# A change to a kernel

A Trainium2 kernel in Tile. Each change is traced through the code before it is run; then its result is given, and at the end why.

## The kernel

This version passes the check below. Parts that the changes do not touch are left out, as marked.

~~~python
from contextlib import ExitStack
import numpy as np
import concourse.bass as bass
import concourse.tile as tile
from concourse import mybir
from concourse._compat import with_exitstack
from concourse.masks import make_causal_mask, make_identity
F32 = mybir.dt.float32
BF16 = mybir.dt.bfloat16
AF = mybir.ActivationFunctionType
ALU = mybir.AluOpType
AX = mybir.AxisListType
ENG = mybir.EngineType
PSUM = bass.MemoryType.PSUM
P = 128
B = 2
L = 1024
D = 128
NT = B * L // P
TPB = L // P
EPS = 1e-5
class Ctx:
    def __init__(self, ctx, tc, dram):
        nc = tc.nc
        self.nc, self.tc, self.dram = nc, tc, dram
        self.const = ctx.enter_context(tc.tile_pool(name="const", bufs=1))
        self.small = ctx.enter_context(tc.tile_pool(name="small", bufs=4))
        self.x = self.const.tile([P, NT, D], F32, name="x_res")
        self.ident = self.const.tile([P, P], F32, name="ident")
        make_identity(nc, self.ident)
        self.eps = self.const.tile([P, 1], F32, name="eps")
        nc.vector.memset(self.eps, EPS)
    def load(self, name, src, shape, eng=None, pool=None):
        t = (pool or self.const).tile(shape, F32, name=name)
        (eng or self.nc.sync).dma_start(out=t, in_=src)
        return t
def layernorm(g, src, dst, nt):
    nc = g.nc
    st = g.small.tile([P, nt, 6], F32, name="ln_st")
    mv = g.small.tile([P, nt, 2], F32, name="ln_mv")
    for t in range(nt):
        nc.vector.bn_stats(st[:, t, :], src[:, t, :])
        nc.vector.bn_aggr(mv[:, t, :], st[:, t, :])
    rs = g.small.tile([P, nt], F32, name="ln_rs")
    nc.scalar.activation(rs, mv[:, :, 1], AF.Sqrt, bias=g.eps)
    nc.vector.reciprocal(rs, rs)
    for t in range(nt):
        nc.vector.tensor_scalar(
            dst[:, t, :], src[:, t, :], mv[:, t, 0:1], rs[:, t : t + 1], ALU.subtract, ALU.mult
        )
def transpose4(g, ps, src):
    for t in range(4):
        g.nc.tensor.transpose(ps[:, t, :], src[:, t, :], g.ident)
def latent_attention(g, w):
    nc, tc = g.nc, g.tc
    C, J, LD = 4, 4, 32
    with ExitStack() as es:
        pool = lambda name, bufs, **kw: es.enter_context(tc.tile_pool(name=name, bufs=bufs, **kw))
        big = pool("a0_big", 1)
        wc = big.tile([P, 16 * LD], F32, name="a0_wc")
        wvo = big.tile([P, C, D], F32, name="a0_wvo")
        qT = big.tile([P, C, B * L], F32, name="a0_qT")
        latT = big.tile([P, B * L], F32, name="a0_latT")
        lat = big.tile([P, NT, LD], F32, name="a0_lat")
        mask = big.tile([P, P], BF16, name="a0_mask")
        identb = big.tile([P, P], BF16, name="a0_identb")
        nc.vector.tensor_copy(identb, g.ident)
        with tc.tile_pool(name="a0_mk", bufs=1) as mk:
            maskf = mk.tile([P, P], F32, name="a0_maskf")
            make_causal_mask(nc, maskf, mask_val=-3.0e38)
            nc.vector.tensor_copy(mask, maskf)
        addm = big.tile([P, C, P], BF16, name="a0_addm")
        ones = big.tile([P, C, LD], F32, name="a0_ones")
        nc.vector.memset(ones, 0.0)
        pick = big.tile([P, C, P], F32, name="a0_pick")
        nc.vector.memset(pick, 0.0)
        for c in range(C):
            nc.vector.memset(ones[:, c, c::C], 1.0)
            for j in range(J):
                q = slice(32 * j, 32 * j + 32)
                first = 32 * j + 3 * c
                hot = g.small.tile([P, 1], F32, name="a0_hot")
# ... lines 83 to 87 left out
        with tc.tile_pool(name="a0_prep", bufs=1) as prep, tc.tile_pool(name="a0_pp", bufs=6, space=PSUM) as pp:
# ... lines 89 to 91 left out
            wk4 = prep.tile([P, J, LD], F32, name="a0_wk4")
            for j in range(J):
                nc.gpsimd.tensor_copy(wk4[:, j, :], w["wkd"])
            psw = pp.tile([P, 512], F32, name="a0_ps")
# ... lines 96 to 100 left out
            psv = pp.tile([P, C, D], F32, name="a0_ps")
# ... lines 102 to 107 left out
            for n in range(4):
                cols = bass.ts(n, 512)
                u = prep.tile([P, 4, D], F32, name="a0_u", bufs=2)
                uT = prep.tile([P, 512], F32, name="a0_uT", bufs=2)
                layernorm(g, g.x[:, 4 * n : 4 * n + 4, :], u, 4)
                pt = pp.tile([P, 4, P], F32, name="a0_ps")
                transpose4(g, pt, u)
                nc.vector.tensor_copy(uT, pt.rearrange("p a b -> p (a b)"))
                pl = pp.tile([P, 512], F32, name="a0_ps")
                nc.tensor.matmul(pl, wk4.rearrange("p a b -> p (a b)"), uT, start=True, stop=True)
                nc.scalar.copy(latT[:, cols], pl)
                plt = pp.tile([P, 4, LD], F32, name="a0_ps")
# ... lines 120 to 124 left out
                for c in range(C):
                    pq = pp.tile([P, 512], F32, name="a0_ps")
# ... lines 127 to 131 left out
        seq = pool("a0_seq", 1)
        work = pool("a0_work", 2)
        def row_maxima(b, ps):
            nm = seq.tile([P, 2, TPB, C * J], F32, name="a0_nm")
            for i in range(TPB):
                q = bass.ds(b * L + i * P, P)
                nk = (i + 1) * P
                for c in range(C):
                    for half, n0 in enumerate(range(0, nk, 512)):
                        n = min(nk - n0, 512)
                        s = ps.tile([P, J, 512], F32, name="a0_s")
# ... lines 143 to 160 left out
            terms = seq.tile([P, TPB, P], BF16, name="a0_terms")
            nc.gpsimd.memset(terms, 0.0)
            rest = nm[:, 0].rearrange("p i (c j) -> p i j c", c=C)
            for t in range(3):
                part = terms.rearrange("p i (j r) -> p i j r", j=J)[:, :, :, t : 3 * C : 3]
                nc.vector.tensor_copy(part, rest)
                if t < 2:
                    left = seq.tile([P, TPB, J, C], F32, name=f"a0_left{t}")
                    nc.vector.tensor_sub(left, rest, part)
                    rest = left
            pt = ps.tile([P, TPB, P], BF16, name="a0_mt")
            for i in range(TPB):
                nc.tensor.transpose(pt[:, i, :], terms[:, i, :], identb)
            nmT = seq.tile([P, L], BF16, name="a0_nmT", bufs=2)
            nc.vector.tensor_copy(nmT, pt.rearrange("p a b -> p (a b)"))
            return nmT
        def attend(b, nmT, ps, ps_o):
            for half in range(2):
                kbs = list(range(4 * half + 4))
                dT = ps_o.tile([P, 512], F32, name="a0_dT")
                oU = work.tile([P, C, 512], F32, name="a0_oU")
                oTs = {}
                def exponentials(c, kb):
                    off = max(kb * P - half * 512, 0)
                    q0 = b * L + half * 512 + off
                    n = 512 - off
                    ss = [ps.tile([P, 2, 512], F32, name="a0_st") for _ in range(2)]
                    for j in range(J):
                        quad = slice(32 * j, 32 * j + 32)
                        nc.tensor.matmul(
                            ss[j // 2][:, j % 2, off:],
                            latT[quad, b * L + kb * P : b * L + kb * P + P],
                            qT[quad, c, q0 : q0 + n],
                            start=True,
                            stop=False,
                        )
                    for j in range(J):
                        quad = slice(32 * j, 32 * j + 32)
                        nc.tensor.matmul(
                            ss[j // 2][:, j % 2, off:],
                            addm[quad, c, :],
                            nmT[quad, half * 512 + off : half * 512 + 512],
                            start=False,
                            stop=True,
                        )
                    pTs = []
                    for s in ss:
                        pT = work.tile([P, 2, 512], F32, name="a0_pT", bufs=6)
                        nc.scalar.activation(pT[:, :, off:], s[:, :, off:], AF.Exp)
                        if kb * P >= half * 512:
                            diag = pT[:, :, off : off + P]
                            nc.gpsimd.affine_select(
                                out=diag,
                                in_=diag,
                                pattern=[[0, 2], [1, P]],
                                compare_op=ALU.is_ge,
                                fill=0.0,
                                base=0,
                                channel_multiplier=-1,
                            )
                        pTs.append(pT)
                    return pTs, off
                def weigh(c, kb, pTs, off):
                    if kb == 0:
                        oTs[c] = ps_o.tile([P, 512], F32, name="a0_oT")
                    for j in range(J):
                        nc.tensor.matmul(
                            oTs[c][32 * j : 32 * j + 32, off:],
                            lat[:, b * TPB + kb, :],
                            pTs[j // 2][:, j % 2, off:],
                            start=(kb == 0),
                            stop=(kb == kbs[-1]),
                        )
                    for j in range(J):
                        nc.tensor.matmul(
                            dT[32 * j : 32 * j + 32, off:],
                            ones[:, c, :],
                            pTs[j // 2][:, j % 2, off:],
                            start=(c == 0 and kb == 0),
                            stop=(c == C - 1 and kb == kbs[-1]),
                        )
                    if kb == kbs[-1]:
                        nc.vector.tensor_copy(oU[:, c, :], oTs.pop(c))
# ... lines 244 to 250 left out
                rec = work.tile([P, 512], F32, name="a0_rec")
                nc.vector.reciprocal(rec, dT)
                oT = work.tile([P, C, 512], F32, name="a0_on")
                for c in range(C):
                    rr = ps.tile([P, 2, 512], F32, name="a0_st")
                    nc.tensor.matmul(rr[:, 0, :], pick[:, c, :], rec, start=True, stop=True)
                    nc.vector.tensor_mul(oT[:, c, :], oU[:, c, :], rr[:, 0, :])
                for i in range(4):
                    pf = ps.tile([P, 2, 512], F32, name="a0_st")
# ... lines 260 to 266 left out
        with tc.tile_pool(name="a0_ps_a", bufs=2, space=PSUM) as ps:
            for b in range(B):
                nmTs.append(row_maxima(b, _Tagged(ps, "a0_s")))
        with (
            tc.tile_pool(name="a0_ps_b", bufs=3, space=PSUM) as ps,
            tc.tile_pool(name="a0_ps_o", bufs=1, space=PSUM) as ps_o,
# ... lines 273 to 275 left out
class _Tagged:
    def __init__(self, pool, tag):
        self.pool, self.tag = pool, tag
    def tile(self, *args, **kw):
        return self.pool.tile(*args, tag=self.tag, **kw)
def _spikes(y):
    beta, one = np.float32(0.9), np.float32(1.0)
    mem, count = np.float32(0.0), 0
    for _ in range(5):
        reset = one if mem - one > 0 else np.float32(0.0)
        mem = beta * mem + y - reset * one
        count += int(mem - one > 0)
    return count
def _fires_from(count):
    low, high = (int(np.float32(v).view(np.int32)) for v in (0.0, 2.0))
    while high - low > 1:
        mid = (low + high) // 2
        if _spikes(np.int32(mid).view(np.float32)) >= count:
            high = mid
        else:
            low = mid
    return float(np.int32(high).view(np.float32))
SPIKES_AT = [_fires_from(count) for count in range(1, 6)]
def spiking_ffn(g, w):
    nc, tc = g.nc, g.tc
    FC = 4
    with ExitStack() as es:
        pool = lambda name, bufs, **kw: es.enter_context(tc.tile_pool(name=name, bufs=bufs, **kw))
        work = pool("f0_work", 2)
# ... lines 305 to 307 left out
        for n in range(4):
            xs = g.x[:, 4 * n : 4 * n + 4, :]
            u = work.tile([P, 4, D], F32, name="f0_u")
            layernorm(g, xs, u, 4)
            pt = ps_t.tile([P, 4, P], F32, name="f0_pt")
            transpose4(g, pt, u)
            uT = work.tile([P, 512], F32, name="f0_uT")
            nc.scalar.copy(uT, pt.rearrange("p a b -> p (a b)"))
            hT = work.tile([P, FC, 512], F32, name="f0_hT")
            for fc in range(FC):
                ph = ps_h.tile([P, 512], F32, name="f0_ph")
                nc.tensor.matmul(ph, w["wfcT"][:, bass.ts(fc, P)], uT, start=True, stop=True)
                r = work.tile([P, 512], F32, name="f0_r")
                nc.scalar.activation(r, ph, AF.Relu)
                nc.gpsimd.tensor_mul(hT[:, fc, :], r, r)
            py = ps_y.tile([P, 4, D], F32, name="f0_py")
# ... lines 324 to 328 left out
            cnt = work.tile([P, 512], F32, name="f0_cnt")
            yv = py.rearrange("p a b -> p (a b)")
            nc.vector.tensor_scalar(cnt, yv, SPIKES_AT[0], None, ALU.is_ge)
            for level in SPIKES_AT[1:]:
                c2 = work.tile([P, 512], F32, name="f0_cnt")
# ... lines 334 to 337 left out
def state_space(g, w):
    nc, tc = g.nc, g.tc
    EB, R, S, N, CH = 2, 4, 4, 16, 512
    with ExitStack() as es:
        pool = lambda name, bufs, **kw: es.enter_context(tc.tile_pool(name=name, bufs=bufs, **kw))
        one = pool("s_one", 1)
        seq = pool("s_seq", 1)
        work = pool("s_work", 2)
        ps = pool("s_ps", 8, space=PSUM)
        def bank(name):
            return ps.tile([P, CH], F32, name=name, tag="s_bank")
        negA = one.tile([P, EB * R * S], F32, name="s_negA")
        nc.scalar.activation(negA, w["A_logT"], AF.Exp)
        nc.vector.tensor_scalar(negA, negA, -1.0, None, ALU.mult)
        pick = one.tile([P, S, N, 8], F32, name="s_pick")
        fold = one.tile([P, S, 32], F32, name="s_fold")
        nc.vector.memset(fold, 0.0)
        byrow = one.tile([P, 8], F32, name="s_byrow")
# ... lines 356 to 364 left out
        inw = one.tile([P, 4, 2 * P], F32, name="s_inw")
        nc.gpsimd.tensor_mul(inw, w["conv_row"], w["in_wT"].unsqueeze(1).to_broadcast([P, 4, 2 * P]))
        def project(lhs, rows=P):
            pm = bank("s_pm")
            for k, (a, r) in enumerate(lhs):
                nc.tensor.matmul(pm[:rows], a, r, start=(k == 0), stop=(k == len(lhs) - 1))
            return pm[:rows]
        chunks = [(n, bass.ts(n, CH)) for n in range(2)]
        for b in range(B):
            tiles = slice(b * TPB, (b + 1) * TPB)
            xb = g.x[:, tiles, :]
            u = seq.tile([P, TPB, D], F32, name="s_u")
            st = g.small.tile([P, TPB, 6], F32, name="ln_st")
            mv = g.small.tile([P, TPB, 2], F32, name="ln_mv")
# ... lines 379 to 381 left out
            rs = g.small.tile([P, TPB], F32, name="ln_rs")
            nc.scalar.activation(rs, mv[:, :, 1], AF.Sqrt, bias=g.eps)
            nc.vector.reciprocal(rs, rs)
            rr = g.small.tile([P, TPB], F32, name="s_rr")
# ... lines 386 to 389 left out
            un = seq.tile([P, TPB, D], F32, name="s_un", tag="s_l0")
# ... lines 391 to 395 left out
            xnT = seq.tile([P, L + 3], F32, name="s_xnT", tag="s_l1")
# ... lines 397 to 405 left out
            gate = seq.tile([P, EB, L], F32, name="s_gate")
            xc = seq.tile([P, EB, L], F32, name="s_xc")
# ... lines 408 to 415 left out
            rT = seq.tile([64, L], F32, name="s_rT")
            Bx = seq.tile([P, L], F32, name="s_Bx")
            Cx = seq.tile([P, L], F32, name="s_Cx")
# ... lines 419 to 423 left out
            delta = seq.tile([P, EB, L], F32, name="s_delta")
            dtx = seq.tile([P, EB, L], F32, name="s_dtx")
            for e in range(EB):
                z = work.tile([P, L], F32, name="s_z", bufs=1)
                v = work.tile([P, L], F32, name="s_v", bufs=1)
# ... lines 429 to 433 left out
                ln = work.tile([P, L], F32, name="s_ln", bufs=1)
                nc.scalar.activation(ln, v, AF.Ln, bias=1.0)
                rnd = work.tile([P, L], F32, name="s_rnd", bufs=1)
# ... lines 437 to 442 left out
            yg = seq.tile([P, EB, L], F32, name="s_yg", tag="s_l0")
            states = {}
            def repeat(e, s, n, r):
                cols = bass.ts(n, CH)
                pd, px = [bank("s_pd") for _ in range(2)], [bank("s_px") for _ in range(2)]
                for outs, src, row in ((pd, delta, r), (px, dtx, (r + 2) % R)):
                    for k in range(2):
                        q = slice(32 * (row + k), 32 * (row + k) + 32)
                        nc.tensor.matmul(
                            outs[k], pick[q, s].rearrange("p n i -> p (n i)"), src[q, e, cols], start=True, stop=True
                        )
                decays = []
                for k in range(2):
                    a = work.tile([P, CH], F32, name="s_a", bufs=4)
                    tile_ = (e * R + r + k) * S + s
                    nc.scalar.activation(a, pd[k], AF.Exp, scale=negA[:, tile_ : tile_ + 1])
                    decays.append(a)
                return decays, px
            def recur(e, s, n, r, a, px):
                cols = bass.ts(n, CH)
                nc.vector.tensor_mul(px, px, Bx[:, cols])
                h = work.tile([P, CH], F32, name="s_h", bufs=8)
                first = states.pop((s, r))[:, CH - 1 : CH] if n else 0.0
                nc.vector.tensor_tensor_scan(h, a, px, first, ALU.mult, ALU.add)
                states[s, r] = h
                hc = work.tile([P, CH], F32, name="s_hc", bufs=8)
                nc.gpsimd.tensor_mul(hc, h, Cx[:, cols])
                return hc
            def sums(e, s, n, hcs, py):
                for r in range(R):
                    nc.tensor.matmul(
                        py[n][32 * r : 32 * r + 32, :], fold[:, s, :], hcs[r], start=(s == 0), stop=(s == S - 1)
                    )
                if s == S - 1:
                    cols = bass.ts(n, CH)
                    nc.vector.scalar_tensor_tensor(
                        yg[:, e, cols], xc[:, e, cols], w["W_D"][:, e, :], py[n], ALU.mult, ALU.add
                    )
                    nc.gpsimd.tensor_mul(yg[:, e, cols], yg[:, e, cols], gate[:, e, cols])
            groups = [(e, s, n) for e in range(EB) for s in range(S) for n in range(2)]
            pairs = [(*gr, r) for gr in groups for r in (0, 2)]
            pys, hcs = {}, {}
            with tc.manual_schedule(engines={ENG.PE}):
                ahead = repeat(*pairs[0])
                for p, (e, s, n, r) in enumerate(pairs):
                    decays, px = ahead
                    if p + 1 < len(pairs):
                        ahead = repeat(*pairs[p + 1])
                    if r == 2 and p > 1:
                        pe, ps_, pn = groups[p // 2 - 1]
                        if ps_ == 0:
                            pys.setdefault(pe, {})[pn] = bank("s_py")
                        sums(pe, ps_, pn, hcs.pop(p // 2 - 1), pys[pe])
                    for k in range(2):
                        hcs.setdefault(p // 2, []).append(recur(e, s, n, r + k, decays[k], px[k]))
                sums(*groups[-1], hcs.pop(len(groups) - 1), pys[EB - 1])
            for n, cols in chunks:
                po = bank("s_po").rearrange("p (a b) -> p a b", a=4)
                for t in range(4):
                    for e in range(EB):
                        nc.tensor.matmul(
                            po[:, t, :],
                            yg[:, e, bass.ts(4 * n + t, P)],
                            w["out_wT"][:, e, :],
                            start=(e == 0),
                            stop=(e == EB - 1),
                        )
                xn = g.x[:, b * TPB + 4 * n : b * TPB + 4 * n + 4, :]
                nc.vector.tensor_add(xn, xn, po)
def linear_attention(g, w):
    nc, tc = g.nc, g.tc
    H, HD = 4, 32
    with ExitStack() as es:
        pool = lambda name, bufs, **kw: es.enter_context(tc.tile_pool(name=name, bufs=bufs, **kw))
        seq = pool("l_seq", 2)
        ps_m = pool("l_ps_m", 3, space=PSUM)
        ps_c = pool("l_ps_c", 1, space=PSUM)
        for b in range(B):
            tiles = slice(b * TPB, (b + 1) * TPB)
            u = seq.tile([P, TPB, D], F32, name="l_u")
            layernorm(g, g.x[:, tiles, :], u, TPB)
            un = seq.tile([P, TPB, D], F32, name="l_un")
            layernorm(g, u, un, TPB)
            pt = ps_m.tile([P, TPB, P], F32, name="l_pm")
            for t in range(TPB):
                nc.tensor.transpose(pt[:, t, :], un[:, t, :], g.ident)
            xnT = seq.tile([P, L], F32, name="l_xnT")
            nc.vector.tensor_scalar(
                xnT, pt.rearrange("p a b -> p (a b)"), w["gamma"], w["beta"], ALU.mult, ALU.add
            )
            def project(cols):
                pm = ps_m.tile([P, L], F32, name="l_pm")
                for n0 in range(0, L, 512):
                    nc.tensor.matmul(
                        pm[:, n0 : n0 + 512], w["w_qkv1"][:, cols], xnT[:, n0 : n0 + 512], start=True, stop=True
                    )
                return pm
            pk = project(slice(P, 2 * P))
            nmax = g.small.tile([P, 1], F32, name="l_nmax")
            nc.vector.tensor_reduce(nmax, pk, AX.X, ALU.max, negate=True)
            kT = seq.tile([P, L], F32, name="l_kT")
            den = g.small.tile([P, 1], F32, name="l_den")
            nc.scalar.activation(kT, pk, AF.Exp, bias=nmax, accum_out=den)
            rec = g.small.tile([P, 1], F32, name="l_rec")
            nc.vector.reciprocal(rec, den)
            pq = project(slice(0, P))
            qT = seq.tile([P, L], F32, name="l_qT")
            nc.scalar.mul(qT, pq, HD**-0.5)
            pv = ps_m.tile([P, TPB, P], F32, name="l_pm")
            for t in range(TPB):
                nc.tensor.matmul(
                    pv[:, t, :], xnT[:, bass.ts(t, P)], w["w_qkv1"][:, 2 * P : 3 * P], start=True, stop=True
                )
            v = seq.tile([P, TPB, P], F32, name="l_v")
            nc.scalar.copy(v, pv)
            pkt = ps_m.tile([P, TPB, P], F32, name="l_pm")
            for t in range(TPB):
                nc.tensor.transpose(pkt[:, t, :], kT[:, bass.ts(t, P)], g.ident)
            k = seq.tile([P, TPB, P], F32, name="l_k")
            nc.vector.tensor_copy(k, pkt)
            pc = ps_c.tile([P, P], F32, name="l_pc")
            for t in range(TPB):
                nc.tensor.matmul(pc, k[:, t, :], v[:, t, :], start=(t == 0), stop=(t == TPB - 1))
            ctx = seq.tile([P, P], F32, name="l_ctx")
            nc.gpsimd.memset(ctx, 0.0)
            for h in range(H):
                q = slice(HD * h, HD * h + HD)
                nc.vector.tensor_scalar(ctx[q, q], pc[q, q], rec[q, :], None, ALU.mult)
            pa = ps_m.tile([P, L], F32, name="l_pm")
            for n0 in range(0, L, 512):
                nc.tensor.matmul(pa[:, n0 : n0 + 512], ctx, qT[:, n0 : n0 + 512], start=True, stop=True)
            aT = seq.tile([P, L], F32, name="l_aT")
            nc.scalar.copy(aT, pa)
            po = ps_m.tile([P, TPB, D], F32, name="l_pm")
            for t in range(TPB):
                nc.tensor.matmul(po[:, t, :], aT[:, bass.ts(t, P)], w["w_out1"], start=True, stop=True)
            nc.gpsimd.tensor_add(u, u, w["b_out1"].unsqueeze(1).to_broadcast([P, TPB, D]))
            nc.vector.tensor_add(u, u, po)
            nc.gpsimd.tensor_add(g.x[:, tiles, :], g.x[:, tiles, :], u)
def experts_ffn(g, w):
    nc, tc = g.nc, g.tc
    NE, FC = 8, 4
    with ExitStack() as es:
        pool = lambda name, bufs, **kw: es.enter_context(tc.tile_pool(name=name, bufs=bufs, **kw))
        work = pool("e_work", 3)
        ps_g = pool("e_ps_g", 2, space=PSUM)
        ps_u = pool("e_ps_u", 2, space=PSUM)
        ps_o = pool("e_ps_o", 2, space=PSUM)
        ps_t = pool("e_ps_t", 2, space=PSUM)
        for n in range(4):
            xs = g.x[:, 4 * n : 4 * n + 4, :]
            u = work.tile([P, 4, D], F32, name="e_u")
            layernorm(g, xs, u, 4)
            pt = ps_t.tile([P, 4, P], F32, name="e_pt")
            transpose4(g, pt, u)
            uT = work.tile([P, 512], F32, name="e_uT")
            nc.vector.tensor_copy(uT, pt.rearrange("p a b -> p (a b)"))
            po = ps_o.tile([P, 512], F32, name="e_po")
            for e in range(NE):
                for fc in range(FC):
                    f = bass.ts(fc, P)
                    pg = ps_g.tile([P, 512], F32, name="e_pg")
                    nc.tensor.matmul(pg, w["Wg"][:, e, f], uT, start=True, stop=True)
                    pu = ps_u.tile([P, 512], F32, name="e_pu")
                    nc.tensor.matmul(pu, w["Wu"][:, e, f], uT, start=True, stop=True)
                    sg = work.tile([P, 512], F32, name="e_sg")
                    nc.scalar.activation(sg, pg, AF.Silu)
                    h = work.tile([P, 512], F32, name="e_h")
                    nc.vector.tensor_mul(h, sg, pu)
                    nc.tensor.matmul(
                        po,
                        w["Wd"][:, e, fc, :],
                        h,
                        start=(e == 0 and fc == 0),
                        stop=(e == NE - 1 and fc == FC - 1),
                    )
            oT = work.tile([P, 512], F32, name="e_oT")
            nc.scalar.copy(oT, po)
            pt = ps_t.tile([P, 4, P], F32, name="e_pt")
            transpose4(g, pt, oT.rearrange("p (a b) -> p a b", a=4))
            nc.vector.tensor_add(xs, xs, pt)
def head_softmax_attention(g, w):
    nc, tc = g.nc, g.tc
    J, K, HD, H = 4, 4, 8, 16
    scale = HD**-0.5
    with ExitStack() as es:
        pool = lambda name, bufs, **kw: es.enter_context(tc.tile_pool(name=name, bufs=bufs, **kw))
        one = pool("h_one", 1)
        seq = pool("h_seq", 1)
        work = pool("h_work", 2)
        ps_s = pool("h_ps_s", 1, space=PSUM)
        ps_d = pool("h_ps_d", 2, space=PSUM)
        ps_o = pool("h_ps_o", 2, space=PSUM)
        keep = one.tile([P, K], F32, name="h_keep")
        for k in range(K):
            nc.vector.tensor_reduce(
                keep[:, k : k + 1],
                g.ident.rearrange("p (j k d) -> p k j d", j=J, k=K)[:, k],
                AX.XY,
                ALU.add,
            )
        for b in range(B):
            tiles = slice(b * TPB, (b + 1) * TPB)
            u = seq.tile([P, TPB, D], F32, name="h_u")
            layernorm(g, g.x[:, tiles, :], u, TPB)
            uT = seq.tile([P, L], F32, name="h_uT")
            pt = ps_s.tile([P, J, 512], F32, name="h_s")
            for t in range(TPB):
                nc.tensor.transpose(pt[:, t // 4, bass.ts(t % 4, P)], u[:, t, :], g.ident)
            nc.scalar.copy(uT, pt[:, 0:2, :].rearrange("p a b -> p (a b)"))
            pm = ps_s.tile([P, J, 512], F32, name="h_s")
            for which in range(2):
                for n in range(2):
                    nc.tensor.matmul(
                        pm[:, 2 * which + n, :],
                        w["w_qkv2"][:, bass.ts(which, P)],
                        uT[:, bass.ts(n, 512)],
                        start=True,
                        stop=True,
                    )
            qz = seq.tile([P, K, L], F32, name="h_qz")
            for k in range(K):
                nc.vector.tensor_scalar(
                    qz[:, k, :],
                    pm[:, 0:2, :].rearrange("p a b -> p (a b)"),
                    w["b_qk2"][:, 0:1],
                    keep[:, k : k + 1],
                    ALU.add,
                    ALU.mult,
                )
            kT = seq.tile([P, L], F32, name="h_kT")
            nc.vector.tensor_scalar(
                kT, pm[:, 2:4, :].rearrange("p a b -> p (a b)"), w["b_qk2"][:, 1:2], None, ALU.add
            )
            pv = ps_s.tile([P, J, 512], F32, name="h_s")
            for t in range(TPB):
                nc.tensor.matmul(
                    pv[:, t // 4, bass.ts(t % 4, P)],
                    uT[:, bass.ts(t, P)],
                    w["w_qkv2"][:, 2 * P : 3 * P],
                    start=True,
                    stop=True,
                )
            vz = seq.tile([P, TPB, J, K, K * HD], F32, name="h_vz")
            nc.gpsimd.memset(vz, 0.0)
            v5 = pv[:, 0:2, :].rearrange("p a (t j k d) -> p (a t) j k d", t=4, j=J, k=K)
            b5 = w["b_v2"].rearrange("p (j k d) -> p j k d", j=J, k=K)
            for k in range(K):
                for t in range(TPB):
                    nc.vector.tensor_tensor(
                        vz[:, t, :, k, k * HD : (k + 1) * HD], v5[:, t, :, k, :], b5[:, :, k, :], ALU.add
                    )
            def products(qb, kb):
                s = ps_s.tile([P, J, 512], F32, name="h_s")
                for j in range(J):
                    quad = slice(32 * j, 32 * j + 32)
                    nc.tensor.matmul(
                        s[:, j, :].rearrange("p (k q) -> p k q", k=K),
                        kT[quad, bass.ts(kb, P)],
                        qz[quad, :, bass.ts(qb, P)],
                        start=True,
                        stop=True,
                    )
                return s
            def exponentials(s):
                heads = s.rearrange("p j (k q) -> p (j k) q", k=K)
                m = work.tile([P, P], F32, name="h_m")
                nc.vector.tensor_reduce(m, heads.rearrange("p h q -> p q h"), AX.X, ALU.max)
                e = work.tile([P, H, P], F32, name="h_e", bufs=4)
                nc.vector.tensor_sub(e, heads, m.unsqueeze(1).to_broadcast([P, H, P]))
                for half in range(2):
                    eh = e[:, 8 * half : 8 * half + 8, :]
                    nc.scalar.activation(eh, eh, AF.Exp, scale=scale)
                return e
            def pairs(e):
                e2 = work.tile([P, 4, P], F32, name="h_e2")
                nc.gpsimd.tensor_add(e2, e[:, 0:4, :], e[:, 4:8, :])
                return e2
            def denominators(e, e2):
                pd = ps_d.tile([P, P], F32, name="h_pd")
                terms = [e[:, h, :] for h in range(8, H)] + [e2[:, h, :] for h in range(4)]
                for k, term in enumerate(terms):
                    nc.tensor.matmul(pd, g.ident, term, start=(k == 0), stop=(k == len(terms) - 1))
                return pd
            def inverse(pd):
                r = work.tile([P, P], F32, name="h_r")
                nc.vector.reciprocal(r, pd)
                return r
            def normalize(e, r):
                a = work.tile([P, H, P], F32, name="h_a", bufs=3)
                nc.gpsimd.tensor_mul(a, e, r.unsqueeze(1).to_broadcast([P, H, P]))
                return a
            def weigh(qb, kb, a, po):
                for k in range(K):
                    for j in range(J):
                        nc.tensor.matmul(
                            po[32 * j : 32 * j + 32, :],
                            vz[:, kb, j, k, :],
                            a[:, 4 * j + k, :],
                            start=(kb == 0 and k == 0),
                            stop=(kb == TPB - 1 and k == K - 1),
                        )
            def finish(qb, po):
                oT = work.tile([P, P], F32, name="h_oT")
                nc.scalar.copy(oT, po)
                pf = ps_d.tile([P, D], F32, name="h_pd")
                nc.tensor.matmul(pf, oT, w["w_proj2"], start=True, stop=True)
                o = work.tile([P, D], F32, name="h_y")
                nc.vector.tensor_add(o, w["b_proj2"], pf)
                xt = g.x[:, b * TPB + qb, :]
                nc.gpsimd.tensor_add(xt, xt, o)
            blocks = [(qb, kb) for qb in range(TPB) for kb in range(TPB)]
            n = len(blocks)
            e_, d_, a_ = {}, {}, {}
            done = None
            with tc.manual_schedule(engines={ENG.PE, ENG.DVE, ENG.Pool}):
                for i in range(-1, n + 2):
                    if i + 1 < n:
                        s = products(*blocks[i + 1])
                    r = inverse(d_.pop(i - 1)) if 0 <= i - 1 < n else None
                    if i + 1 < n:
                        e_[i + 1] = exponentials(s)
                    if 0 <= i < n:
                        d_[i] = denominators(e_[i], pairs(e_[i]))
                    if r is not None:
                        a_[i - 1] = normalize(e_.pop(i - 1), r)
                    if done is not None:
                        finish(*done)
                        done = None
                    if 0 <= i - 2 < n:
                        qb, kb = blocks[i - 2]
                        if kb == 0:
                            po = ps_o.tile([P, P], F32, name="h_po")
                        weigh(qb, kb, a_.pop(i - 2), po)
                        if kb == TPB - 1:
                            done = (qb, po)
                if done is not None:
                    finish(*done)
PHASES = [
# ... lines 782 to 786 left out
    experts_ffn,
    head_softmax_attention,
    experts_ffn,
]
@with_exitstack
def kernel_body(ctx: ExitStack, tc: tile.TileContext, d: dict, out: bass.AP, phases=PHASES):
    g = Ctx(ctx, tc, d)
    nc = tc.nc
    xd = d["x"].rearrange("(n p) c -> p n c", p=P)
    for n in range(4):
        nc.sync.dma_start(out=g.x[:, 4 * n : 4 * n + 4, :], in_=xd[:, 4 * n : 4 * n + 4, :])
    w = {}
    w["wfcT"] = g.load("wfcT", d["wfcT"], [P, 512])
    w["wprojT"] = g.load("wprojT", d["wprojT"].rearrange("(c p) o -> p c o", p=P), [P, 4, D])
    for name in ("norm_w", "skip_wT", "in_wT", "wd2T", "gamma", "beta", "w_qkv1", "w_out1", "w_qkv2", "w_proj2"):
        w[name] = g.load(name, d[name], list(d[name].shape))
    for name in ("conv_b", "wd1T", "wd2_b", "wb8T", "wc8T", "W_D", "out_wT"):
        n = d[name].shape[1]
        w[name] = g.load(name, d[name].rearrange("(e p) c -> p e c", p=P), [P, 2, n])
    w["A_logT"] = g.load("A_logT", d["A_logT"], [P, 32])
    w["conv_row"] = g.load("conv_row", d["conv_row"].partition_broadcast(P), [P, 4, 2 * P])
    w["b_qk2"] = g.load("b_qk2", d["b_qk2"], [P, 2])
    for name in ("b_out1", "b_v2", "b_proj2"):
        w[name] = g.load(name, d[name].partition_broadcast(P), [P, D])
    for name in ("Wg", "Wu"):
        w[name] = g.const.tile([P, 8, 512], F32, name=name)
    w["Wd"] = g.const.tile([P, 8, 4, D], F32, name="Wd")
    for e in range(8):
        for name in ("Wg", "Wu"):
            nc.sync.dma_start(out=w[name][:, e, :], in_=d[name][e])
        nc.sync.dma_start(out=w["Wd"][:, e], in_=d["Wd"][e].rearrange("(c p) o -> p c o", p=P))
    for phase in phases:
        phase(g, w)
    od = out.rearrange("(n p) c -> p n c", p=P)
    for n in range(4):
        nc.sync.dma_start(out=od[:, 4 * n : 4 * n + 4, :], in_=g.x[:, 4 * n : 4 * n + 4, :])
def layouts(inputs):
    import numpy as np
    a = {k: np.asarray(v) for k, v in inputs.items()}
    A, S, F = "L0_attn_a_", "L0_attn_b_", "L0_ffn_"
    Q, M, E = "L1_attn_a_", "L1_attn_b_", "L1_ffn_"
    col = lambda v: v.reshape(-1, 1)
    d = {
        "x": a[A + "x_bld"].reshape(B * L, D),
# ... lines 831 to 855 left out
        "w_qkv2": a[M + "w_qkv"],
        "b_qk2": a[M + "b_qkv"][: 2 * D].reshape(2, D).T,
        "b_v2": a[M + "b_qkv"][2 * D :],
        "w_proj2": a[M + "w_proj"],
        "b_proj2": a[M + "b_proj"],
        "Wg": a[E + "Wg"],
        "Wu": a[E + "Wu"],
        "Wd": a[E + "Wd"],
    }
    return {k: np.ascontiguousarray(v) for k, v in d.items()}
def kernel(**inputs):
    import concourse.bacc as _bacc
# ... lines 868 to 870 left out
    for name, a in layouts(inputs).items():
        arrays[f"in_{name}_dram"] = a
        args[name] = nc.dram_tensor(f"in_{name}_dram", a.shape, mybir.dt.from_np(a.dtype), kind="ExternalInput").ap()
    out = nc.dram_tensor("out_0_dram", (B * L, D), F32, kind="ExternalOutput").ap()
    with tile.TileContext(nc, schedule_with_timeline_sim=True) as tc:
        kernel_body(tc, args, out)
    r = _run(nc, [arrays], core_ids=[0])
    return r.results[0]["out_0_dram"].reshape(B, L, D)
~~~

## The check

Each version is built for the chip and then run in the instruction-level simulator with its race detector on. The run must end, and the outputs must be finite and agree with the reference within bounds. A version can fail by a data race, a semaphore race, a deadlock, NaN or inf, wrong values, a read of memory that it has not written, or a refusal by the build. The simulator fills memory that was never written with NaN and refuses most reads of bytes that still belong to an earlier tile. Tile gives a tile its slot at its first write; tiles of one tag take their slots in the order in which the code first writes them, while other ready work may be reordered; a deadlock over slots is found when the kernel is built. The race detector takes semaphore waits and drains, with what follows from them, as order. Queue order serves between TensorE's matmuls and transposes, except in the row-tile case below; on another engine it does not order a compute instruction's write after an earlier compute instruction's read, whatever the distance. It also counts as data races, when nothing orders them, two engines on one PSUM bank and 32-partition quadrant, reads included; two matmuls from different row tiles of one tiling mode into one bank and quadrant; and two Pool instructions in which different Q7 cores both read or both write the same 16 partitions, the cores being counted from each operand's start partition. A wait on an engine's compute instruction covers its earlier compute instructions. Most reads of SBUF or PSUM bytes last written under another tensor's name are refused, padding included.

## Change 1, to the kernel above

~~~diff
--- before.py
+++ after.py
@@ -579,7 +579,7 @@
             nc.gpsimd.tensor_add(u, u, w["b_out1"].unsqueeze(1).to_broadcast([P, TPB, D]))
             nc.vector.tensor_add(u, u, po)
             nc.gpsimd.tensor_add(g.x[:, tiles, :], g.x[:, tiles, :], u)
-def experts_ffn(g, w):
+def experts_ffn(g, w, chunks):
     nc, tc = g.nc, g.tc
     NE, FC = 8, 4
     with ExitStack() as es:
@@ -589,7 +589,7 @@
         ps_u = pool("e_ps_u", 2, space=PSUM)
         ps_o = pool("e_ps_o", 2, space=PSUM)
         ps_t = pool("e_ps_t", 2, space=PSUM)
-        for n in range(4):
+        for n in chunks:
             xs = g.x[:, 4 * n : 4 * n + 4, :]
             u = work.tile([P, 4, D], F32, name="e_u")
             layernorm(g, xs, u, 4)
@@ -621,7 +621,74 @@
             pt = ps_t.tile([P, 4, P], F32, name="e_pt")
             transpose4(g, pt, oT.rearrange("p (a b) -> p a b", a=4))
             nc.vector.tensor_add(xs, xs, pt)
-def head_softmax_attention(g, w):
+class ExpertStream:
+    NE, FC, NB = 8, 4, 2
+    def __init__(self, g, w, work, ps, ps_out):
+        self.g, self.w, self.work, self.ps, self.ps_out = g, w, work, ps, ps_out
+        self.units, self.fresh, self.gated, self.ready, self.sums = [], [], [], [], []
+        self.u, self.uT = {}, {}
+    def normalize(self, chunk):
+        self.u[chunk] = self.work.tile([P, 2, D], F32, name="e_u")
+        layernorm(self.g, self.g.x[:, 2 * chunk : 2 * chunk + 2, :], self.u[chunk], 2)
+    def begin(self, chunk):
+        g, nc = self.g, self.g.nc
+        u = self.u.pop(chunk)
+        pt = self.ps.tile([P, 2, P], F32, name="e_pgu")
+        for t in range(2):
+            nc.tensor.transpose(pt[:, t, :], u[:, t, :], g.ident)
+        self.uT[chunk] = self.work.tile([P, 2 * P], F32, name="e_uT")
+        nc.scalar.copy(self.uT[chunk], pt.rearrange("p a b -> p (a b)"))
+        self.units += [(chunk, e, fc) for e in range(self.NE) for fc in range(self.FC)]
+    def products(self):
+        nc, w = self.g.nc, self.w
+        for _ in range(2):
+            if self.units:
+                chunk, e, fc = self.units.pop(0)
+                f = bass.ts(fc, P)
+                pgu = self.ps.tile([P, 2, 2 * P], F32, name="e_pgu")
+                for k, name in enumerate(("Wg", "Wu")):
+                    nc.tensor.matmul(pgu[:, k, :], w[name][:, e, f], self.uT[chunk], start=True, stop=True)
+                self.fresh.append((chunk, e, fc, pgu))
+    def gates(self):
+        nc = self.g.nc
+        for chunk, e, fc, pgu in self.fresh:
+            sg = self.work.tile([P, 2 * P], F32, name="e_sg", bufs=4)
+            nc.scalar.activation(sg, pgu[:, 0, :], AF.Silu)
+            self.gated.append((chunk, e, fc, pgu, sg))
+        self.fresh = []
+    def multiply(self):
+        nc = self.g.nc
+        for chunk, e, fc, pgu, sg in self.gated:
+            h = self.work.tile([P, 2 * P], F32, name="e_h", bufs=6)
+            nc.vector.tensor_mul(h, sg, pgu[:, 1, :])
+            self.ready.append((chunk, e, fc, h))
+        self.gated = []
+    def outputs(self):
+        nc = self.g.nc
+        if self.ready:
+            two, self.ready = self.ready[:2], self.ready[2:]
+            po = self.ps_out()
+            for t in range(2):
+                for k, (_, e, fc, h) in enumerate(two):
+                    nc.tensor.matmul(
+                        po[:, t, :], h[:, bass.ts(t, P)], self.w["Wd"][:, e, fc, :], start=(k == 0), stop=(k == 1)
+                    )
+            self.sums.append((two[0][0], po))
+    def add(self):
+        for chunk, po in self.sums:
+            xt = self.g.x[:, 2 * chunk : 2 * chunk + 2, :]
+            self.g.nc.vector.tensor_add(xt, xt, po)
+        self.sums = []
+    def slot(self):
+        self.outputs()
+        self.add()
+        self.products()
+        self.gates()
+        self.multiply()
+    def drain(self):
+        while self.units or self.ready:
+            self.slot()
+def heads_and_experts(g, w):
     nc, tc = g.nc, g.tc
     J, K, HD, H = 4, 4, 8, 16
     scale = HD**-0.5
@@ -630,9 +697,11 @@
         one = pool("h_one", 1)
         seq = pool("h_seq", 1)
         work = pool("h_work", 2)
+        ework = pool("e_work", 2)
         ps_s = pool("h_ps_s", 1, space=PSUM)
-        ps_d = pool("h_ps_d", 2, space=PSUM)
-        ps_o = pool("h_ps_o", 2, space=PSUM)
+        ps_d = pool("h_ps_d", 1, space=PSUM)
+        ps_o = pool("h_ps_o", 1, space=PSUM)
+        ps_e = pool("e_ps", 2, space=PSUM)
         keep = one.tile([P, K], F32, name="h_keep")
         for k in range(K):
             nc.vector.tensor_reduce(
@@ -641,15 +710,22 @@
                 AX.XY,
                 ALU.add,
             )
-        for b in range(B):
+        ex = ExpertStream(g, w, ework, ps_e, lambda: ps_d.tile([P, 2, D], F32, name="h_pd"))
+        qz = seq.tile([P, K, L], F32, name="h_qz")
+        kT = seq.tile([P, L], F32, name="h_kT")
+        vz = seq.tile([P, TPB, J, K, K * HD], F32, name="h_vz")
+        nc.gpsimd.memset(vz, 0.0)
+        def prepare(b):
             tiles = slice(b * TPB, (b + 1) * TPB)
             u = seq.tile([P, TPB, D], F32, name="h_u")
             layernorm(g, g.x[:, tiles, :], u, TPB)
+            yield
             uT = seq.tile([P, L], F32, name="h_uT")
             pt = ps_s.tile([P, J, 512], F32, name="h_s")
             for t in range(TPB):
                 nc.tensor.transpose(pt[:, t // 4, bass.ts(t % 4, P)], u[:, t, :], g.ident)
             nc.scalar.copy(uT, pt[:, 0:2, :].rearrange("p a b -> p (a b)"))
+            yield
             pm = ps_s.tile([P, J, 512], F32, name="h_s")
             for which in range(2):
                 for n in range(2):
@@ -660,7 +736,7 @@
                         start=True,
                         stop=True,
                     )
-            qz = seq.tile([P, K, L], F32, name="h_qz")
+            yield
             for k in range(K):
                 nc.vector.tensor_scalar(
                     qz[:, k, :],
@@ -670,10 +746,10 @@
                     ALU.add,
                     ALU.mult,
                 )
-            kT = seq.tile([P, L], F32, name="h_kT")
-            nc.vector.tensor_scalar(
-                kT, pm[:, 2:4, :].rearrange("p a b -> p (a b)"), w["b_qk2"][:, 1:2], None, ALU.add
+            nc.scalar.activation(
+                kT, pm[:, 2:4, :].rearrange("p a b -> p (a b)"), AF.Identity, bias=w["b_qk2"][:, 1:2]
             )
+            yield
             pv = ps_s.tile([P, J, 512], F32, name="h_s")
             for t in range(TPB):
                 nc.tensor.matmul(
@@ -683,8 +759,7 @@
                     start=True,
                     stop=True,
                 )
-            vz = seq.tile([P, TPB, J, K, K * HD], F32, name="h_vz")
-            nc.gpsimd.memset(vz, 0.0)
+            yield
             v5 = pv[:, 0:2, :].rearrange("p a (t j k d) -> p (a t) j k d", t=4, j=J, k=K)
             b5 = w["b_v2"].rearrange("p (j k d) -> p j k d", j=J, k=K)
             for k in range(K):
@@ -692,101 +767,121 @@
                     nc.vector.tensor_tensor(
                         vz[:, t, :, k, k * HD : (k + 1) * HD], v5[:, t, :, k, :], b5[:, :, k, :], ALU.add
                     )
-            def products(qb, kb):
-                s = ps_s.tile([P, J, 512], F32, name="h_s")
+            yield
+        def products(qb, kb):
+            s = ps_s.tile([P, J, 512], F32, name="h_s")
+            for j in range(J):
+                quad = slice(32 * j, 32 * j + 32)
+                nc.tensor.matmul(
+                    s[:, j, :].rearrange("p (k q) -> p k q", k=K),
+                    kT[quad, bass.ts(kb, P)],
+                    qz[quad, :, bass.ts(qb, P)],
+                    start=True,
+                    stop=True,
+                )
+            return s.rearrange("p j (k q) -> p (j k) q", k=K)
+        def maxima(heads):
+            m = work.tile([P, P], F32, name="h_m")
+            nc.vector.tensor_reduce(m, heads.rearrange("p h q -> p q h"), AX.X, ALU.max)
+            return m
+        def exponentials(heads, m):
+            e = work.tile([P, H, P], F32, name="h_e", bufs=3)
+            nc.vector.tensor_sub(e, heads, m.unsqueeze(1).to_broadcast([P, H, P]))
+            for half in range(2):
+                eh = e[:, 8 * half : 8 * half + 8, :]
+                nc.scalar.activation(eh, eh, AF.Exp, scale=scale)
+            return e
+        def pairs(e):
+            e2 = work.tile([P, 8, P], F32, name="h_e2")
+            for half in range(2):
+                h0 = 8 * half
+                nc.gpsimd.tensor_add(e2[:, 4 * half : 4 * half + 4, :], e[:, h0 : h0 + 4, :], e[:, h0 + 4 : h0 + 8, :])
+            return e2
+        def denominators(e2):
+            pd = ps_d.tile([P, 2, D], F32, name="h_pd")[:, 0, :]
+            for k in range(8):
+                nc.tensor.matmul(pd, g.ident, e2[:, k, :], start=(k == 0), stop=(k == 7))
+            return pd
+        def inverse(pd):
+            r = work.tile([P, P], F32, name="h_r")
+            nc.vector.reciprocal(r, pd)
+            return r
+        def normalize(e, r):
+            a = work.tile([P, H, P], F32, name="h_a")
+            nc.gpsimd.tensor_mul(a, e, r.unsqueeze(1).to_broadcast([P, H, P]))
+            return a
+        def weigh(kb, a, po):
+            for k in range(K):
                 for j in range(J):
-                    quad = slice(32 * j, 32 * j + 32)
                     nc.tensor.matmul(
-                        s[:, j, :].rearrange("p (k q) -> p k q", k=K),
-                        kT[quad, bass.ts(kb, P)],
-                        qz[quad, :, bass.ts(qb, P)],
-                        start=True,
-                        stop=True,
+                        po[32 * j : 32 * j + 32, :],
+                        vz[:, kb, j, k, :],
+                        a[:, 4 * j + k, :],
+                        start=(kb == 0 and k == 0),
+                        stop=(kb == TPB - 1 and k == K - 1),
                     )
-                return s
-            def exponentials(s):
-                heads = s.rearrange("p j (k q) -> p (j k) q", k=K)
-                m = work.tile([P, P], F32, name="h_m")
-                nc.vector.tensor_reduce(m, heads.rearrange("p h q -> p q h"), AX.X, ALU.max)
-                e = work.tile([P, H, P], F32, name="h_e", bufs=4)
-                nc.vector.tensor_sub(e, heads, m.unsqueeze(1).to_broadcast([P, H, P]))
-                for half in range(2):
-                    eh = e[:, 8 * half : 8 * half + 8, :]
-                    nc.scalar.activation(eh, eh, AF.Exp, scale=scale)
-                return e
-            def pairs(e):
-                e2 = work.tile([P, 4, P], F32, name="h_e2")
-                nc.gpsimd.tensor_add(e2, e[:, 0:4, :], e[:, 4:8, :])
-                return e2
-            def denominators(e, e2):
-                pd = ps_d.tile([P, P], F32, name="h_pd")
-                terms = [e[:, h, :] for h in range(8, H)] + [e2[:, h, :] for h in range(4)]
-                for k, term in enumerate(terms):
-                    nc.tensor.matmul(pd, g.ident, term, start=(k == 0), stop=(k == len(terms) - 1))
-                return pd
-            def inverse(pd):
-                r = work.tile([P, P], F32, name="h_r")
-                nc.vector.reciprocal(r, pd)
-                return r
-            def normalize(e, r):
-                a = work.tile([P, H, P], F32, name="h_a", bufs=3)
-                nc.gpsimd.tensor_mul(a, e, r.unsqueeze(1).to_broadcast([P, H, P]))
-                return a
-            def weigh(qb, kb, a, po):
-                for k in range(K):
-                    for j in range(J):
-                        nc.tensor.matmul(
-                            po[32 * j : 32 * j + 32, :],
-                            vz[:, kb, j, k, :],
-                            a[:, 4 * j + k, :],
-                            start=(kb == 0 and k == 0),
-                            stop=(kb == TPB - 1 and k == K - 1),
-                        )
-            def finish(qb, po):
-                oT = work.tile([P, P], F32, name="h_oT")
-                nc.scalar.copy(oT, po)
-                pf = ps_d.tile([P, D], F32, name="h_pd")
-                nc.tensor.matmul(pf, oT, w["w_proj2"], start=True, stop=True)
-                o = work.tile([P, D], F32, name="h_y")
-                nc.vector.tensor_add(o, w["b_proj2"], pf)
-                xt = g.x[:, b * TPB + qb, :]
-                nc.gpsimd.tensor_add(xt, xt, o)
-            blocks = [(qb, kb) for qb in range(TPB) for kb in range(TPB)]
-            n = len(blocks)
-            e_, d_, a_ = {}, {}, {}
-            done = None
-            with tc.manual_schedule(engines={ENG.PE, ENG.DVE, ENG.Pool}):
-                for i in range(-1, n + 2):
+        def finish(b, qb, oT):
+            pf = ps_d.tile([P, 2, D], F32, name="h_pd")[:, 0, :]
+            nc.tensor.matmul(pf, oT, w["w_proj2"], start=True, stop=True)
+            o = work.tile([P, D], F32, name="h_y")
+            nc.vector.tensor_add(o, w["b_proj2"], pf)
+            xt = g.x[:, b * TPB + qb, :]
+            nc.vector.tensor_add(xt, xt, o)
+        blocks = [(qb, kb) for qb in range(TPB) for kb in range(TPB)]
+        n = len(blocks)
+        with tc.manual_schedule(engines={ENG.PE, ENG.DVE, ENG.Pool, ENG.Activation}):
+            for b in range(B):
+                other = [4, 5, 6, 7] if b == 0 else [0, 1, 2, 3]
+                ex.normalize(other[0])
+                ex.begin(other.pop(0))
+                for _ in prepare(b):
+                    ex.slot()
+                e_, d_, a_ = {}, {}, {}
+                done = po = oT = None
+                for i in range(-1, n + 3):
                     if i + 1 < n:
-                        s = products(*blocks[i + 1])
+                        heads = products(*blocks[i + 1])
                     r = inverse(d_.pop(i - 1)) if 0 <= i - 1 < n else None
+                    if done is not None:
+                        finish(b, done, oT)
+                        done = None
+                    ex.outputs()
+                    ex.multiply()
+                    if other and len(ex.units) <= 4:
+                        ex.begin(other.pop(0))
+                    ex.products()
                     if i + 1 < n:
-                        e_[i + 1] = exponentials(s)
-                    if 0 <= i < n:
-                        d_[i] = denominators(e_[i], pairs(e_[i]))
+                        m = maxima(heads)
+                    ex.add()
+                    e2 = pairs(e_[i]) if 0 <= i < n else None
+                    ex.gates()
+                    if i + 1 < n:
+                        e_[i + 1] = exponentials(heads, m)
+                    if other and len(ex.units) in (6, 7):
+                        ex.normalize(other[0])
+                    if e2 is not None:
+                        d_[i] = denominators(e2)
                     if r is not None:
                         a_[i - 1] = normalize(e_.pop(i - 1), r)
-                    if done is not None:
-                        finish(*done)
-                        done = None
                     if 0 <= i - 2 < n:
                         qb, kb = blocks[i - 2]
                         if kb == 0:
                             po = ps_o.tile([P, P], F32, name="h_po")
-                        weigh(qb, kb, a_.pop(i - 2), po)
+                        weigh(kb, a_.pop(i - 2), po)
                         if kb == TPB - 1:
-                            done = (qb, po)
-                if done is not None:
-                    finish(*done)
+                            done = qb
+                            oT = work.tile([P, P], F32, name="h_oT")
+                            nc.scalar.copy(oT, po)
+                ex.drain()
 PHASES = [
     latent_attention,
     spiking_ffn,
     state_space,
     spiking_ffn,
     linear_attention,
-    experts_ffn,
-    head_softmax_attention,
-    experts_ffn,
+    lambda g, w: experts_ffn(g, w, [0, 1]),
+    heads_and_experts,
+    lambda g, w: experts_ffn(g, w, [2, 3]),
 ]
 @with_exitstack
 def kernel_body(ctx: ExitStack, tc: tile.TileContext, d: dict, out: bass.AP, phases=PHASES):
~~~

### Trace

1. The diff, hunk by hunk.
- `experts_ffn` takes `chunks` and loops over it; tiles are unchanged.
- New `ExpertStream`: SBUF tags `e_u`, `e_uT` (2 slots), `e_sg` (4), `e_h` (6); PSUM tag `e_pgu`; its output tile comes from `ps_d`, tag `h_pd`; it adds into `g.x`.
- Pools: `e_work` added, `h_ps_d` and `h_ps_o` drop to 1 slot, `e_ps` has 2.
- `qz`, `kT`, `vz` and the `vz` memset move out of the batch loop; `prepare` becomes a generator; `kT` is written by a ScalarE Identity.
- `h_e` 4 to 3 slots, `h_a` 3 to 2, `h_e2` grows to 8 rows; `denominators` sums 8 terms; `finish` adds on VectorE.
- The manual schedule now also fixes Activation and covers both batches.
- `PHASES`: experts on [0, 1], the merged phase, experts on [2, 3].

2. Phase meaning. Each batch needs experts, attention, experts. Batch 0 (tiles 0 to 7): `experts_ffn [0, 1]`, attention at b=0, stream chunks 0 to 3 at b=1. Batch 1: stream chunks 4 to 7 (tiles 8 to 15) at b=0, attention at b=1, `experts_ffn [2, 3]`. The order is right provided each stream finishes. Each chunk is normalized before any of its own adds into `g.x`.

3. PSUM. `h_s` is 4×512×4 B = 4 banks; `h_pd` 1 KiB, 1 bank; `h_po` 1 bank; `e_pgu` 2 KiB × 2 = 2 banks. The total is 8 of 8, which fits.

4. SBUF per partition. Constants: `x` 8 KiB, `Wg`, `Wu`, `Wd` 48 KiB, the rest roughly 20 KiB; several shapes come from the part of `layouts` that is left out. `h_seq`: 4+4+16+4+16 = 44 KiB. `h_work`: `h_e` 24, `h_e2` 8, `h_a` 16, small tiles 4, together 52 KiB (before: 32+4+24+4 = 64). `e_work`: 2+2+4+6 = 14 KiB. The net growth is 2 KiB, and the sum is near 190 of about 208 KiB. No shortage follows.

5. Stream counts in `prepare`. `begin` queues 32 units. There are six yields, so six `slot()` calls of two units each: 20 remain. Each slot runs outputs, add, products, gates, multiply, so after the sixth, `ready` holds 2 and `fresh` and `gated` are empty.

6. Stream counts in the loop. i=-1: units go 20 to 18; in general 16-2i remain after `products`. At i=5, 6 remain and `normalize` runs. At i=6, `begin` sees 6, products leave 4. At i=7, `begin` sees 4 and adds 32, products leave 34. The period is 16: normalize at 21 and 37, begin at 23 and 39. After i=39, 34 remain and reach 0 at i=56. Those last units are gated at 56, multiplied at 57, and output and added at 58, well before the end at i=66. `drain` finds nothing. Counts stay even, so each pair in `outputs` belongs to one chunk, and `stop=(k == 1)` is always reached.

7. Does `e_pgu` with 2 slots close a cycle in an ordinary trip? The `products` matmuls of trip i need both tiles of trip i-1 released. Their readers are `gates` (trip i-1, ScalarE) and `multiply` (trip i, VectorE, traced before `ex.products()`). Every releasing reader precedes the new writer in trace order, so this closes. At i=7, `begin` takes a slot after `multiply`; its reader `nc.scalar.copy(self.uT…)` is traced at once. The second `pgu` then waits on that copy, which is earlier in trace order. No cycle there.

8. Does `h_pd` with 1 slot close a cycle? The order in trip i is: `inverse` reads pd(i-1); `finish` writes `pf` and reads it at once; `outputs` writes `po`; `ex.add()` reads it; `denominators` writes pd(i). Each tile's last reader is traced before the next tile's first write. At i=64, `inverse` takes pd(63), so nothing is left live. In `slot`, add follows outputs directly. The single slot suffices.

9. `h_s` with 1 slot inside `prepare`. `pt` is read by the `uT` copy before the yield. `pm` is read by `qz` and `kT` before `pv` is written. `pv` is read by the `vz` adds before `products` at i=-1. In the loop, `heads` is read by `maxima` and the `tensor_sub` within its own trip. Those `qz` and `kT` readers are on VectorE and ScalarE, in banks 0-1 and 2-3, so they share no bank.

10. SBUF slots. `h_e`: at trip i, `exponentials` first writes e(i+1) while e(i) and e(i-1) are live, because `normalize(e_.pop(i - 1), r)` comes later. That is 3 of 3, and e(i-2) was last read in trip i-1. `h_a`: `normalize` writes a(i-1) while a(i-2) waits for `weigh`, 2 of 2; a(i-3) was read in trip i-1. `e_h`: at most 4 of 6. `e_sg`: 2 new while 2 were read earlier in the trip. `e_uT`: at i=7 the new one is written while the old still serves 4 units, 2 of 2. `h_po`: its reader, the `oT` copy, is traced right after the last `weigh`, one trip before the next first write. All counts hold.

11. Accumulation in `outputs`. `po[:, 0, :]` and `po[:, 1, :]` share a bank. The loop has `t` outside, so group 0 completes before `start` of group 1. The Trainium skill, "PSUM — Partial Sum Buffer", states that a first matmul clears the written-bits of the bank but not the data, so group 0's sums survive. Shapes: `h` slice [128 f, 128 tokens] transposed times `Wd` [128 f, 128] gives token-major output, matching `xt`. In `pgu` both matmuls are single groups. The bank is read by ScalarE (half 0), then VectorE (half 1), and the multiply waits on `sg`, which orders them.

12. Values. `pairs` sums rows 0-3 with 4-7 and 8-11 with 12-15; eight terms cover all 16 heads. `kT` with Identity and a [P, 1] bias is the same add. `vz` is one tile now: the memset writes it whole once, and each batch overwrites only the diagonal blocks. The last `done` is set at i=65 (block 63) and finished at i=66, the final value of `range(-1, n + 3)`. Pool instructions all start at partition 0 and cover 128 partitions. Writes to `g.x` in the phase are all on VectorE and tracked as tile accesses. Expert contributions are added in 16 steps per chunk, a rounding change only. Silu and Exp alternating costs table loads; the Trainium skill, "ScalarE: Activation LUTs", states that a load is placed before each activation that needs one.

13. Weighing. No fault was found. The riskiest accesses are the single-slot `h_pd` under a fixed order on four engines, closed by `ex.add()` preceding `denominators(e2)`, and the exactly full `h_e` and `e_pgu` tags. The SBUF total could not be formed exactly. The version should pass.

Verdict before the run: it passes the check (chance of passing: 77 in 100).

### Result

The version passed the check. It also gave the right result on a Trainium2 chip.

## Why change 1 passed

A near version deadlocked:

~~~text
DeadlockException: Deadlock detected!
Tile e_pgu_7651 (needed by I-7652, InstMatmult from kernel.py::673) is waiting for a slot of tag 'e_pgu' (without tag= or offset=, a tile's tag is its name) of pool 'e_ps' (bufs=2); all of that tag's slots are held by e_pgu_7635, e_pgu_7638.
If the tiles on a line above must be live at the same time, raise bufs= for their tag or give some of them another tag.
  line 964, in kernel: with tile.TileContext(nc, schedule_with_timeline_sim=True) as tc:
~~~

From that version to this one (the hunks that bear on the fault; 4 others are left out):

~~~diff
--- before.py
+++ after.py
@@ -658,29 +660,32 @@
         nc = self.g.nc
         for chunk, e, fc, pgu, sg in self.gated:
-            h = self.work.tile([P, 2 * P], F32, name="e_h", bufs=8)
+            h = self.work.tile([P, 2 * P], F32, name="e_h", bufs=6)
             nc.vector.tensor_mul(h, sg, pgu[:, 1, :])
             self.ready.append((chunk, e, fc, h))
         self.gated = []
     def outputs(self):
-        g, nc = self.g, self.g.nc
-        if len(self.ready) < 4:
-            return
-        four, self.ready = self.ready[:4], self.ready[4:]
-        chunk = four[0][0]
-        po = self.ps.tile([P, 2, D], F32, name="e_pgu")
-        for t in range(2):
-            for k, (_, e, fc, h) in enumerate(four):
-                nc.tensor.matmul(
-                    po[:, t, :], h[:, bass.ts(t, P)], self.w["Wd"][:, e, fc, :], start=(k == 0), stop=(k == 3)
-                )
-        xt = g.x[:, 2 * chunk : 2 * chunk + 2, :]
-        nc.vector.tensor_add(xt, xt, po)
+        nc = self.g.nc
+        if self.ready:
+            two, self.ready = self.ready[:2], self.ready[2:]
+            po = self.ps_out()
+            for t in range(2):
+                for k, (_, e, fc, h) in enumerate(two):
+                    nc.tensor.matmul(
+                        po[:, t, :], h[:, bass.ts(t, P)], self.w["Wd"][:, e, fc, :], start=(k == 0), stop=(k == 1)
+                    )
+            self.sums.append((two[0][0], po))
+    def add(self):
+        for chunk, po in self.sums:
+            xt = self.g.x[:, 2 * chunk : 2 * chunk + 2, :]
+            self.g.nc.vector.tensor_add(xt, xt, po)
+        self.sums = []
     def slot(self):
         self.outputs()
+        self.add()
         self.products()
         self.gates()
         self.multiply()
     def drain(self):
-        while self.units or self.fresh or self.gated or self.ready:
+        while self.units or self.ready:
             self.slot()
 def heads_and_experts(g, w):
@@ -706,5 +711,5 @@
                 ALU.add,
             )
-        ex = ExpertStream(g, w, ework, ps_e)
+        ex = ExpertStream(g, w, ework, ps_e, lambda: ps_d.tile([P, 2, D], F32, name="h_pd"))
         qz = seq.tile([P, K, L], F32, name="h_qz")
         kT = seq.tile([P, L], F32, name="h_kT")
@@ -816,5 +822,5 @@
                     )
         def finish(b, qb, oT):
-            pf = ps_e.tile([P, D], F32, name="e_pgu")
+            pf = ps_d.tile([P, 2, D], F32, name="h_pd")[:, 0, :]
             nc.tensor.matmul(pf, oT, w["w_proj2"], start=True, stop=True)
             o = work.tile([P, D], F32, name="h_y")
@@ -827,34 +833,35 @@
             for b in range(B):
                 other = [4, 5, 6, 7] if b == 0 else [0, 1, 2, 3]
+                ex.normalize(other[0])
                 ex.begin(other.pop(0))
                 for _ in prepare(b):
                     ex.slot()
                 e_, d_, a_ = {}, {}, {}
-                done = po = None
-                for i in range(-1, n + 2):
+                done = po = oT = None
+                for i in range(-1, n + 3):
                     if i + 1 < n:
                         heads = products(*blocks[i + 1])
-                    if len(ex.units) <= 4 and other:
+                    r = inverse(d_.pop(i - 1)) if 0 <= i - 1 < n else None
+                    if done is not None:
+                        finish(b, done, oT)
+                        done = None
+                    ex.outputs()
+                    ex.multiply()
+                    if other and len(ex.units) <= 4:
                         ex.begin(other.pop(0))
                     ex.products()
-                    r = inverse(d_.pop(i - 1)) if 0 <= i - 1 < n else None
-                    ex.multiply()
                     if i + 1 < n:
-                        e_[i + 1] = differences(heads)
+                        m = maxima(heads)
+                    ex.add()
                     e2 = pairs(e_[i]) if 0 <= i < n else None
-                    if done is not None:
-                        oT = work.tile([P, P], F32, name="h_oT")
-                        nc.scalar.copy(oT, po)
                     ex.gates()
                     if i + 1 < n:
-                        exponentials(e_[i + 1])
-                    ex.outputs()
+                        e_[i + 1] = exponentials(heads, m)
+                    if other and len(ex.units) in (6, 7):
+                        ex.normalize(other[0])
                     if e2 is not None:
                         d_[i] = denominators(e2)
                     if r is not None:
                         a_[i - 1] = normalize(e_.pop(i - 1), r)
-                    if done is not None:
-                        finish(b, done, oT)
-                        done = None
                     if 0 <= i - 2 < n:
                         qb, kb = blocks[i - 2]
~~~

The tightest place is tag `e_pgu` in pool `e_ps`, which has two slots while `ex.products()` writes two `pgu` tiles per trip. The rule comes from the code and the message. A tile gets its slot at its first write. Under `tc.manual_schedule`, when all of a tag's slots are held, the last reader of the slot that the new tile is to take must therefore not be queued behind work that waits for the new tile.

The last reader of a `pgu` is `nc.vector.tensor_mul(h, sg, pgu[:, 1, :])`. In the passing loop, `ex.multiply()` stands before `ex.begin(...)` and `ex.products()`, so the previous trip's two tiles are freed first.

The near version runs `ex.products()`, then `ex.multiply()`, then `ex.gates()`, and then `ex.outputs()`, whose `po` is also named `e_pgu`. The two fresh tiles are multiplied only in the next trip. That multiply is queued on VectorE behind `nc.vector.tensor_add(xt, xt, po)`, which waits for `po`, which waits for a slot. The message shows a matmul needing `e_pgu_7651` while `e_pgu_7635` and `e_pgu_7638` hold both slots. Counting from line 658, where the first printed hunk starts in the near version, line 673 is the `nc.tensor.matmul(` of `outputs` that writes `po[:, t, :]`. The waiting tile is therefore `po`, and the holders are the two `pgu` tiles written by `ex.products()` earlier in that trip. The build found the cycle, so no program reached a chip.

The passing version takes `po = self.ps_out()` and `pf` from tag `h_pd`. There `inverse`, the `nc.vector.tensor_add(o, w["b_proj2"], pf)` in `finish`, and `ex.add()` each read their tile before the next one is first written.

The trace in hindsight. Steps 7 and 8 decided it: `multiply` precedes `ex.products()`, and each `h_pd` tile is read before the next is written. The near version's deadlock is on the `e_pgu` tag that step 7 tested. 

Step 4 rested on weight shapes from the left-out part of `layouts` ("roughly 20 KiB"). The successful build settles that SBUF fits. Step 2 took the phase order from the diff's `PHASES` hunk, which prints it in full. The run also settles that the exactly full `h_e` and `h_a` tags of step 10 suffice.

To carry over. When a second stream of work is interleaved under a fixed engine order, list per trip every tile first written under each PSUM tag with one or two slots. Check that the last reader of each slot's holder is traced before the next first write, including output tiles that share the tag by name.
